# A change to a kernel

A Trainium2 kernel in raw Bass. Each change is traced through the code before it is run; then its result is given, and at the end why.

## The inputs

From the reference program:

~~~python
kernel_name = 'mk_cond_resid_d4_seqx_r4_c012d0'
~~~

The reference program's inputs, by name, type and shape:

~~~text
x: float32 [64, 64, 512]
itok_B_0_15: int32 [64]
itok_B_0_6: int32 [64]
itok_Bx257_0_4111: int32 [64, 257]
itok_B_37_3939: int32 [64]
itok_B_0_7: int32 [64]
fside_8xS_0: float32 [8, 64]
L0_cond_W: float32 [16, 512, 512]
L0_cond_b: float32 [16, 512]
L1_cond_W: float32 [512, 512]
L1_cond_A: float32 [8, 16, 512]
L1_cond_Bm: float32 [8, 512, 16]
L1_cond_scalings: float32 [8]
L2_cond_Wq: float32 [512, 512]
L2_cond_Wk: float32 [256, 512]
L2_cond_Wv: float32 [256, 512]
L2_cond_Wo: float32 [512, 512]
L2_cond_q_norm_scale: float32 [64]
L2_cond_k_norm_scale: float32 [64]
L2_cond_k_blocks: float32 [4112, 4, 16, 64]
L2_cond_v_blocks: float32 [4112, 4, 16, 64]
L3_cond_weights: float32 [8, 64, 64]
~~~

## The kernel

This version passes the check below. Parts that the changes do not touch are left out, as marked.

~~~python
import concourse.bass as bass
from concourse import mybir
from contextlib import ExitStack
F32 = mybir.dt.float32
F32R = mybir.dt.float32r
I32 = mybir.dt.int32
ALU = mybir.AluOpType
ACT = mybir.ActivationFunctionType
AX = mybir.AxisListType
NB, T, D = 64, 64, 512
P = 128
DC = D // P
NP = NB // 2
NE, NA, RANK, NS = 16, 8, 16, 8
H, G, HD = 8, 4, 64
GP = G // 2
BLK, NSLOT, NBLK = 16, 257, 4112
WIN = 256
NK = WIN + T
KVD = 2 * G * HD
WSLOT = (WIN + T) // BLK + 1
WHALF = (WSLOT + 1) // 2
NWIN = 254
RUNS = T // BLK + 1
NRUN = NB * RUNS
REAL_COLS = (0, 12, 12 + RUNS * BLK, 12 + RUNS * BLK + NRUN, 13 + RUNS * BLK + NRUN)
REALS = REAL_COLS[4] + 2 * HD
PREP_STEP = NP - 22
MERGE_PARTS = 4
ROW_STEP = NP - 5
EPS = 1e-6
NONE = 60000
BIG = float(2.0 ** 100)
NEGLEN = WIN + WSLOT * BLK
BITS = 9
PAIR = 2
ROWLEN = NK + 2 ** BITS
KV_SLOTS = 8
KV_AHEAD = 2
KV_EARLY = 4
PACE = 3
PV_INCS = 1
WARM, WARM_X, WARM_T, WARM_Q, WARM_KEYS = 9, 6, 6, 24, 26
OWN = P
XT0 = 4 * DC * D
ROT0 = XT0 + 2 * DC * P
TAB0 = ROT0 + 3 * 12 * HD
CS0 = TAB0 + 2 * 2 * 4 * 32
def build(nc, a):
    ctx = ExitStack()
    with ctx:
        def sb(name, shape, dt=F32, scope=ctx):
            return scope.enter_context(nc.sbuf_tensor(name, shape, dt))
        def sem(name):
            return ctx.enter_context(nc.semaphore(name))
        old_pairs = a["kvrows"].rearrange("(q r) n -> q (r n)", r=PAIR)
        new_rows = nc.dram_tensor("new_rows", (NB * T, KVD), F32).ap()
        x2_dram = nc.dram_tensor("x2_dram", (NP, P, D), F32).ap()
        q_dram = nc.dram_tensor("q_dram", (NB, P, GP * P), F32).ap()
        writer = nc.dram_tensor("writer", (NBLK, BLK), I32).ap()
        tok_dram = nc.dram_tensor("tok_dram", (NB, RUNS * BLK), F32).ap()
        blk_dram = nc.dram_tensor("blk_dram", (NB, RUNS), F32).ap()
# ... lines 63 to 85 left out
        same = sb("same", [P, 3, NRUN])
# ... lines 87 to 123 left out
        with ExitStack() as first:
# ... lines 125 to 129 left out
            x1t_hi, x1t_lo, x2t_hi, x2t_lo = (sb(n, [P, DC, P], F32R, first) for n in ("x1t_hi", "x1t_lo", "x2t_hi", "x2t_lo"))
        q_in = sb("q_in", [P, 4, GP, P])
        wo_hi, wo_lo = (sb(n, [P, DC, D], F32R) for n in ("wo_hi", "wo_lo"))
        kt = sb("kt", [P, 2, GP, T + NK])
        big = sb("big", [P, 2 * 2 * G * NK])
        sm = big[:, 0:2 * G * NK].rearrange("p (s g n) -> p s g n", s=2, g=G)
        prob = big[:, 2 * G * NK:].rearrange("p (s n) -> p s n", s=2)
        mask = sb("mask", [P, 2, T + NK])
        neg_max = sb("neg_max", [P, 2, G])
        row_sum = sb("row_sum", [P, 2, G])
        recip = sb("recip", [P, 2, G])
        pt = sb("pt", [P, 2, 2, 2, P])
        pt2 = sb("pt2", [P, 2, P])
        ot_hi, ot_lo = (sb(n, [P, 2, DC, P], F32R) for n in ("ot_hi", "ot_lo"))
        x2_in, x3, x4 = x_in, bias_in, x1
        bd = sb("bd", [P, 2, P])
        sbias = sb("sbias", [P, 2, 1])
        ps = [ctx.enter_context(nc.psum_tensor(f"ps{i}", [P, 512], F32)) for i in range(8)]
        ps_l0, ps_t2, ps_t3, ps_t1, ps_q, ps_kv, ps_la, ps_l1 = ps
        ps_s, ps_kt, ps_pt, ps_pt2, ps_o, ps_x = ps[0:2], ps[2], ps[3:5], ps[5], ps[6], ps[7]
        ps_last, ps_mix = ps[0:2], ps[2:4]
        ld_ids, ld_small, ld_ident, ld_la, ld_w1, ld_lb, ld_wq, ld_wkv, ld_late, ld_wo = (sem(n) for n in (
            "ld_ids", "ld_small", "ld_ident", "ld_la", "ld_w1", "ld_lb", "ld_wq", "ld_wkv", "ld_late", "ld_wo"))
        cols_i, win_idx_ready, win_loaded = sem("cols_i"), sem("win_idx_ready"), sem("win_loaded")
        dv = sem("dv")
        pool_set, gains_ready = sem("pool_set"), sem("gains_ready")
        runs_stored, runs_loaded, none_stored = sem("runs_stored"), sem("runs_loaded"), sem("none_stored")
        merged_ready, writer_stored, table_loaded = sem("merged_ready"), sem("writer_stored"), sem("table_loaded")
        rows_ready, idx_t, idx_ready = sem("rows_ready"), sem("idx_t"), sem("idx_ready")
        ld_in = [sem(f"ld_in{i}") for i in range(2)]
        ld_xt = [sem(f"ld_xt{i}") for i in range(2)]
        ld_w0 = [sem(f"ld_w0{i}") for i in range(4)]
        ld_first, ld_rope = sem("ld_first"), sem("ld_rope")
        l0_done, t1_done, la_done, h_done = sem("l0_done"), sem("t1_done"), sem("la_done"), sem("h_done")
        t2_done, qkv_done, t3_done = sem("t2_done"), sem("qkv_done"), sem("t3_done")
        x1_ready, xam_ready, x2_ready = sem("x1_ready"), sem("xam_ready"), sem("x2_ready")
        ss_ready, ab_ready = sem("ss_ready"), sem("ab_ready")
        wo_hi_ready, wo_lo_ready, othi_ready = sem("wo_hi_ready"), sem("wo_lo_ready"), sem("othi_ready")
        w_hi_ready, w1_lo_ready, wqkv_lo_ready = sem("w_hi_ready"), sem("w1_lo_ready"), sem("wqkv_lo_ready")
        x1hi_ready, x1lo_ready, x2hi_ready, x2lo_ready = (sem(n) for n in ("x1hi_ready", "x1lo_ready", "x2hi_ready", "x2lo_ready"))
        x1t_ready, qt_ready, sqv_ready = sem("x1t_ready"), sem("qt_ready"), sem("sqv_ready")
        xb_ready, tab_ready, rms_a, rms_ready = sem("xb_ready"), sem("tab_ready"), sem("rms_a"), sem("rms_ready")
        rot_sum, rot_ready = sem("rot_sum"), sem("rot_ready")
        kv_done, sqk_ready, v_ready, k_last, q_last = (sem(n) for n in ("kv_done", "sqk_ready", "v_ready", "k_last", "q_last"))
        st_x2 = [sem(f"st_x2{i}") for i in range(2)]
        st_kv = [sem(f"st_kv{i}") for i in range(2)]
        st_q = [sem(f"st_q{i}") for i in range(2)]
        ld_q = [sem(f"ld_q{i}") for i in range(4)]
        ld_pair = [sem(f"ld_pair{i}") for i in range(2)]
        g_old = [sem(f"g_old{i}") for i in range(KV_SLOTS)]
        g_new = [sem(f"g_new{i}") for i in range(KV_SLOTS)]
        s_done, kt_done, pt_done, pv_done = sem("s_done"), sem("kt_done"), sem("pt_done"), sem("pv_done")
        wo_done, l3_done = sem("wo_done"), sem("l3_done")
        ld_mask = sem("ld_mask")
        mask_ready, sm_ready, recip_ready = sem("mask_ready"), sem("sm_ready"), sem("recip_ready")
        pt0_ready, pt1_ready, pt2_ready, ot_ready = sem("pt0_ready"), sem("pt1_ready"), sem("pt2_ready"), sem("ot_ready")
        x3_ready, x4_ready = sem("x3_ready"), sem("x4_ready")
        e_ready, kt_ready, prob_ready = sem("e_ready"), sem("kt_ready"), sem("prob_ready")
        st_out = [sem(f"st_out{i}") for i in range(2)]
        SMALL_DMAS = 2
        IN_DMAS = 5
        TOK_PARTS = 4
        PAIR_DMAS = 5
        def loop(eng, step, slots, first, end, last):
            for n in range(first):
                step(n, n // slots, n % slots)
            with eng.Fori(first // slots, last // slots) as j:
                for s in range(slots):
                    step(j * slots + s, j, s)
            for n in range(last, end):
                step(n, n // slots, n % slots)
        COLUMN_PARTS, WHOLE = ((0, D // 2), (D // 2, D)), ((0, D),)
        def is_last(pair):
            return isinstance(pair, int) and pair == NP - 1
        def on(n, lag, count):
            return not isinstance(n, int) or 0 <= n - lag < count
        def wait(eng, semaphore, value):
            if not isinstance(value, int) or value > 0:
                eng.wait_ge(semaphore, value)
        waits_passed = {"pool": sem("pool_waits_passed"), "dve": sem("dve_waits_passed")}
        def wait_alone(eng, name, semaphore, value):
            wait(eng, semaphore, value)
            if not isinstance(value, int):
                eng.sem_inc(waits_passed[name], 1)
        block = ctx.enter_context(nc.Block())
        @block.sync
        def _(sp):
# ... lines 217 to 304 left out
            for s in range(2):
                sp.dma_start(mask[:, s, 0:T], a["own"]).then_inc(ld_mask, 16)
                sp.dma_start(mask[:, s, NK:], a["own"]).then_inc(ld_mask, 16)
            def load_queries(b, s):
                wait(sp, s_done, b * G - 3 * G if not isinstance(b, int) or b >= 4 else 0)
                if isinstance(b, int) and b == NB - 2:
                    sp.wait_ge(st_q[1], NP // 2 * 16)
                sp.dma_start(q_in[:, s, :, :].rearrange("p g m -> p (g m)"),
                             q_dram[bass.ds(b, 1)].rearrange("o p n -> (o p) n")).then_inc(ld_q[s], 16)
            for b in range(2):
                load_queries(b, b)
            def phase_two(b, j, s):
                if on(b, -2, NB):
                    load_queries(b + 2, (s + 2) % 4)
                if s % 2 == 0 and on(b, 6, NB):
                    k, t = (b // 2 if isinstance(b, int) else j * 2 + s // 2) - 3, 1 - s // 2
                    for i, (n0, n1) in enumerate(COLUMN_PARTS if is_last(k) else WHOLE):
                        sp.wait_ge(x4_ready, k + 1 + i)
                        sp.dma_start(a["out"][bass.ds(k, 1), :, n0:n1].rearrange("o p d -> (o p) d"), x4[:, t, n0:n1]).then_inc(st_out[t], 16)
                if s % 2 == 0 and on(b, 2, NB):
                    k, t = (b // 2 if isinstance(b, int) else j * 2 + s // 2) - 1, 1 - s // 2
# ... lines 326 to 334 left out
            for t in range(2):
                sp.wait_ge(st_out[t], (NP // 2 + (len(COLUMN_PARTS) - 1 if t == (NP - 1) % 2 else 0)) * 16)
                sp.wait_ge(st_kv[t], NP // 2 * 16)
            sp.wait_ge(writer_stored, 48)
            sp.wait_ge(none_stored, 16)
        @block.gpsimd
        def _(pool):
# ... lines 342 to 347 left out
            def store_writers():
                pool.wait_ge(none_stored, 16)
                pool.wait_ge(merged_ready, 1)
                for m in range(3):
                    n = P if m < 2 else NB
                    pool.indirect_dma_start(out=writer, out_offset=bass.IndirectOffsetOnAxis(ap=wr_idx[0:n, m:m + 1], axis=0),
                                            in_=merged_i[0:n, m, :], in_offset=None,
                                            bounds_check=NBLK - 1, oob_is_err=False).then_inc(writer_stored, 16)
            def load_writers(w0, w1):
                pool.wait_ge(writer_stored, 48)
                pool.wait_ge(cols_i, 1)
                for w in range(w0, min(w1, WHALF)):
                    pool.indirect_dma_start(out=table_i[:, w, :], out_offset=None, in_=writer,
                                            in_offset=bass.IndirectOffsetOnAxis(ap=win_both[:, w:w + 1], axis=0)).then_inc(
                                                table_loaded, 16)
            def sum_x_bias(k, j, s):
                pool.wait_ge(ld_in[s], IN_DMAS * 16 * (j + 1) - (2 * 16 if isinstance(s, int) and s == 0 else 0))
                nc.gpsimd.tensor_tensor(xb[:, s, :], x_in[:, s, :], bias_in[:, s, :], ALU.add).then_inc(xb_ready, 1)
            SIDE = {PREP_STEP + 3 * MERGE_PARTS: store_writers}
# ... lines 367 to 398 left out
            def gather_old(b):
                s = b % KV_SLOTS
                if b >= KV_SLOTS:
                    pool.wait_ge(pv_done, PV_INCS * (b - KV_SLOTS + 1))
                if s == ROT0 // (3 * KVD) and b < KV_SLOTS:
                    pool.wait_ge(q_last, 1)
                n = b - KV_AHEAD - PACE + 1
                if n >= 0:
                    pool.wait_ge(s_done, G * n + 2)
                pool.indirect_dma_start(out=kv[:, s, 0:PAIR, :].rearrange("p c n -> p (c n)"), out_offset=None, in_=old_pairs,
                                        in_offset=bass.IndirectOffsetOnAxis(ap=idx[:, b, 0:1], axis=0)).then_inc(g_old[s], 16)
            def gather_first():
                pool.wait_ge(idx_ready, 1)
                pool.wait_ge(l0_done, NP)
                for b in range(KV_EARLY):
                    gather_old(b)
            SIDE[NP - 1] = gather_first
            loop(pool, phase_one, 2, 4, NP + 1, PREP_STEP)
            def last_pow(g0, g1, count):
                t = (NP - 1) % 2
                pool.wait_ge(ss_ready, count)
                nc.gpsimd.tensor_tensor(rms[:, t, g0:g1], ss[:, t, g0:g1], neg_half[:, g0:g1], ALU.pow).then_inc(rms_ready, 1)
# ... lines 421 to 427 left out
            def gather_new(b):
                s = b % KV_SLOTS
                n = b - PACE
                if n == 0:
                    pool.wait_ge(s_done, G)
                if n > 0:
                    pool.wait_ge(pt_done, 3 * n)
                pool.indirect_dma_start(out=kv[0:OWN, s, 2, :], out_offset=None, in_=new_rows,
                                        in_offset=bass.IndirectOffsetOnAxis(ap=idx[0:OWN, b, 3:4], axis=0)).then_inc(g_new[s], 16)
                pool.wait_ge(g_old[s], 16 * (b // KV_SLOTS + 1))
                for c in range(2):
                    if n >= 0 and c == 0:
                        pool.wait_ge(kt_done, 2 * n + 4)
                    if n == -1 and c == 1:
                        pool.wait_ge(s_done, 1)
                    if n >= 0 and c == 1:
                        pool.wait_ge(prob_ready, G * n + 2)
# ... lines 445 to 455 left out
        def _(pe):
            def keep_warm(count):
                for _ in range(count):
                    nc.tensor.transpose(ps_l0[:, 0:P], ident[:, :], ident[:, :])
            def warm_up(count):
                for _ in range(count):
                    nc.tensor.matmul(ps_l1[:, 0:P], none_i[:, 0:P].bitcast(F32), none_i[:, P:2 * P].bitcast(F32), start=True, stop=True)
            def experts(k, j, s):
# ... lines 464 to 472 left out
                for c in range(DC):
# ... lines 474 to 476 left out
                    for h in range(2):
                        last = nc.tensor.matmul(ps_l0[T * h:T * h + T, :], xt[:, s, c, T * h:T * h + T],
                                                w0[:, 2 * s + h, c * D:(c + 1) * D], start=(c == 0), stop=(c == DC - 1))
                last.then_inc(l0_done, 1)
                if isinstance(k, int) and k == 0:
                    warm_up(WARM_X)
            def transpose_x2(k, r):
                pe.wait_ge(x2_ready, k)
                wait(pe, x2lo_ready, k - 1)
                for c in range(DC):
                    last = nc.tensor.transpose(ps_t2[:, c * P:(c + 1) * P], x2[:, r, c * P:(c + 1) * P], ident[:, :])
                last.then_inc(t2_done, 1)
            def project_inputs(k):
                if isinstance(k, int) and k == NP:
# ... lines 491 to 493 left out
                    for ps_out, n0, done in ((ps_kv, D, kv_done), (ps_q, 0, qkv_done)):
                        for x_part, w_part in ((x2t_hi, wqkv_hi), (x2t_hi, wqkv_lo), (x2t_lo, wqkv_hi)):
                            if x_part is x2t_lo:
                                pe.wait_ge(x2lo_ready, k)
                            for c in range(DC):
                                last = nc.tensor.matmul(ps_out[:, :], x_part[:, c, :], w_part[:, c, n0:n0 + D],
                                                        start=(c == 0 and x_part is x2t_hi and w_part is wqkv_hi),
                                                        stop=(c == DC - 1 and x_part is x2t_lo))
                        last.then_inc(done, 1)
                elif on(k, 1, NP):
                    pe.wait_ge(x2hi_ready, k)
# ... lines 505 to 516 left out
                    for ps_out, n0 in ((ps_q, 0), (ps_kv, D)):
# ... lines 518 to 521 left out
                        for c in range(DC):
                            last = nc.tensor.matmul(ps_out[:, :], x2t_hi[:, c, :], wqkv_lo[:, c, n0:n0 + D], start=False, stop=(c == DC - 1))
                    last.then_inc(qkv_done, 1)
            def transpose_queries(k, s):
                if isinstance(k, int) and k == NP + 1:
                    pe.wait_ge(q_last, 1)
                else:
                    pe.wait_ge(rot_ready, k - 1)
                wait(pe, qt_ready, k - 2)
                for c in range(DC):
                    last = nc.tensor.transpose(ps_t3[:, c * P:(c + 1) * P], q_rot[:, s, c * P:(c + 1) * P], ident[:, :])
                last.then_inc(t3_done, 1)
            def phase_one(k, j, s):
                r = 1 - s
# ... lines 536 to 544 left out
                if isinstance(k, int) and k == NP - 1:
                    pe.wait_ge(rows_ready, 1)
                    pe.wait_ge(xam_ready, NP - 1)
                    for c in range(2):
                        nc.tensor.transpose(ps_la[:, (1 + c) * P:(2 + c) * P], rows[0][:, c:WIN:PAIR], ident[:, :])
                    nc.tensor.transpose(ps_la[:, P + WIN:], rows[0][:, WIN:WIN + P], ident[:, :]).then_inc(idx_t, 1)
                if on(k, 2, NP) and not (isinstance(k, int) and k == NP):
                    transpose_queries(k, s)
                if on(k, 0, NP):
# ... lines 554 to 557 left out
                    for c in range(DC):
                        last = nc.tensor.transpose(ps_t1[:, c * P:(c + 1) * P], x1[:, s, c * P:(c + 1) * P], ident[:, :])
                    last.then_inc(t1_done, 1)
                    if isinstance(k, int) and k == 0:
                        warm_up(WARM_T)
# ... lines 563 to 568 left out
                if on(k, 0, NP):
# ... lines 570 to 575 left out
                    for c in range(DC):
                        last = nc.tensor.matmul(ps_la[:, 0:P], lora_a[:, c, :], x1t[:, c, :], start=(c == 0), stop=(c == DC - 1))
                    last.then_inc(la_done, 1)
                    wait(pe, x2_ready, k)
                    if isinstance(k, int) and k == 0:
# ... lines 581 to 584 left out
                    for x_part, w_part in ((x1t_hi, w1_hi), (x1t_hi, w1_lo), (x1t_lo, w1_hi)):
                        for c in range(DC):
                            nc.tensor.matmul(ps_l1[:, :], x_part[:, c, :], w_part[:, c, :],
                                             start=(c == 0 and x_part is x1t_hi and w_part is w1_hi), stop=False)
                    pe.wait_ge(xam_ready, k + 1)
                    if isinstance(k, int) and k == 0:
                        pe.wait_ge(ld_lb, 16)
                    nc.tensor.matmul(ps_l1[:, :], xam[:, s, :], lora_b[:, :], start=False, stop=True).then_inc(h_done, 1)
            loop(pe, phase_one, 2, 4, NP + 2, NP - 2)
            pe.wait_ge(idx_ready, 1)
# ... lines 595 to 597 left out
            pe.wait_ge(qt_ready, NP)
            own_kt = ps_kt[:, 0:T + NK].rearrange("p (n t) -> p n t", t=T)[:, 0::5, :]
            def transpose_keys(b, j, s, p):
                if p == 0:
                    pe.wait_ge(g_old[s], 16 * (j + 1))
                    pe.wait_ge(g_new[s], 48 * (j + 1))
                wait(pe, kt_ready, 2 * b + p)
                for c in range(2):
                    nc.tensor.transpose(ps_kt[:, T + c * P:T + (c + 1) * P], kv[:, s, c, p * P:(p + 1) * P], ident[:, :])
                last = nc.tensor.transpose(own_kt, kv[:, s, 2, p * P:(p + 1) * P], ident[:, :])
                last.then_inc(kt_done, 1)
            keep_warm(WARM_KEYS)
            for p in range(GP):
                transpose_keys(0, 0, 0, p)
            def phase_two(b, j, s):
                r = (s - 1) % KV_SLOTS
                first_half, second_half = s % 2 == 1 and on(b, 3, NB), s % 2 == 0 and on(b, 4, NB)
                pair = (b // 2 if isinstance(b, int) else j * (KV_SLOTS // 2) + s // 2) - (1 if s % 2 else 2)
                pair_s = (s // 2 + s % 2) % 2
                def scores(g):
                    wait(pe, sm_ready, G * b + g - 1)
                    if g % 2 == 0:
                        pe.wait_ge(kt_ready, 2 * b + g // 2 + 1)
                    if g == 0:
                        pe.wait_ge(ld_q[s % 4], 16 * (j * 2 + s // 4 + 1))
                    r0, k0 = HD * (g % 2), T * (1 - g % 2)
                    nc.tensor.matmul(ps_s[g % 2][:, 0:NK], q_in[r0:r0 + HD, s % 4, g // 2, :], kt[r0:r0 + HD, s % 2, g // 2, k0:k0 + NK],
                                     start=True, stop=True).then_inc(s_done, 1)
                def transpose_probs():
                    for p, copied in ((0, pt0_ready), (1, pt1_ready)):
                        pe.wait_ge(prob_ready, G * b - G + 2 * p + 2)
                        wait(pe, copied, b - 1)
                        for q in range(2):
                            for c in range(2):
                                last = nc.tensor.transpose(ps_pt[p][:, (q * 2 + c) * P:(q * 2 + c + 1) * P],
                                                           prob[:, r % 2, (5 * p + 3 * q + c) * P:(5 * p + 3 * q + c + 1) * P], ident[:, :])
                        last.then_inc(pt_done, 1)
                    wait(pe, pt2_ready, b - 1)
                    for p in range(GP):
                        last = nc.tensor.transpose(ps_pt2[:, p * P:(p + 1) * P], prob[:, r % 2, (5 * p + 2) * P:(5 * p + 3) * P], ident[:, :])
                    last.then_inc(pt_done, 1)
                def values():
                    pe.wait_ge(pt0_ready, b)
                    pe.wait_ge(pt1_ready, b)
                    pe.wait_ge(pt2_ready, b)
                    wait(pe, ot_ready, b - 1)
                    for p in range(GP):
                        for c in range(2):
                            for q in range(2):
                                v0 = G * HD + (2 * p + q) * HD
                                nc.tensor.matmul(ps_o[HD * q:HD * q + HD, p * P:(p + 1) * P], kv[:, r, c, v0:v0 + HD], pt[:, p, q, c, :],
                                                 start=(c == 0 and p == 0), stop=False, skip_group_check=True)
                    for p in range(GP):
                        for q in range(2):
                            v0 = G * HD + (2 * p + q) * HD
                            last = nc.tensor.matmul(ps_o[HD * q:HD * q + HD, p * P:(p + 1) * P], kv[T * q:T * q + T, r, 2, v0:v0 + HD],
                                                    pt2[T * q:T * q + T, p, :], start=False, stop=(p == GP - 1), skip_group_check=True)
                    last.then_inc(pv_done, 1)
                def project(chunks, out, n0=0, n1=D):
                    for c in chunks:
                        for n, (o_part, w_part) in enumerate(((ot_hi, wo_hi), (ot_hi, wo_lo), (ot_lo, wo_hi))):
                            last = nc.tensor.matmul(out[:, n0:n1], o_part[:, pair_s, c, :], w_part[:, c, n0:n1],
                                                    start=(c == 0 and n == 0), stop=(c == DC - 1 and n == 2))
                    return last
                if on(b, 0, NB):
                    scores(0)
                    scores(1)
                if on(b, -1, NB):
                    transpose_keys(b + 1, j + (s == KV_SLOTS - 1), (s + 1) % KV_SLOTS, 0)
                behind_probs = isinstance(b, int) and b == NB
                if second_half and not behind_probs and not is_last(pair):
                    project(range(DC // 2, DC), ps_x).then_inc(wo_done, 1)
                if on(b, 1, NB):
                    transpose_probs()
                if second_half and behind_probs:
                    project(range(DC // 2, DC), ps_x).then_inc(wo_done, 1)
                if on(b, 0, NB):
                    scores(2)
                    scores(3)
                if first_half:
                    pe.wait_ge(ot_ready, 2 * pair + 2)
                    if isinstance(b, int) and b == 3:
                        pe.wait_ge(wo_hi_ready, 1)
                        pe.wait_ge(wo_lo_ready, DC)
                    if is_last(pair):
                        for i, (n0, n1) in enumerate(COLUMN_PARTS):
                            project(range(DC), ps_last[i], n0, n1).then_inc(wo_done, 1)
                    else:
                        wait(pe, x4_ready, pair)
                        project(range(DC // 2), ps_x)
                if on(b, -1, NB):
                    transpose_keys(b + 1, j + (s == KV_SLOTS - 1), (s + 1) % KV_SLOTS, 1)
                if behind_probs:
                    values()
                if second_half:
                    pe.wait_ge(ld_pair[pair_s], PAIR_DMAS * 16 * (j * 2 + s // 4))
                    for i, (n0, n1) in enumerate(COLUMN_PARTS if is_last(pair) else WHOLE):
                        pe.wait_ge(x3_ready, pair + 1 + i)
                        nc.tensor.matmul((ps_mix[i] if is_last(pair) else ps_x)[:, n0:n1], bd[:, pair_s, :], x3[:, pair_s, n0:n1],
                                         start=True, stop=True).then_inc(l3_done, 1)
                if on(b, 1, NB) and not behind_probs:
                    values()
            loop(pe, phase_two, KV_SLOTS, KV_SLOTS, NB + 3, NB - KV_SLOTS)
        @block.scalar
        def _(act):
            act.dma_start(numbers[:, :], a["numbers"]).then_inc(ld_small, 16)
            act.dma_start(reals[:, :], a["reals"]).then_inc(ld_small, 16)
            act.wait_ge(ld_w1, 16)
            nc.scalar.activation(w1_hi[:, :, :], w1_stage, ACT.Copy).then_inc(w_hi_ready, 1)
            def copy_queries(k, j, s):
                act.wait_ge(t3_done, k - 1)
                wait(act, st_q[s], 16 * j - 16)
                nc.scalar.activation(q_t[:, s, :, :, :], ps_t3[:, :].rearrange("p (c h t) -> p h c t", c=DC, h=2),
                                     ACT.Copy).then_inc(qt_ready, 1)
            def store_queries(k, s):
                act.wait_ge(qt_ready, k - 1)
                act.dma_start(q_dram[bass.ds(k * 2 - 4, 2)].rearrange("h p n -> p h n"),
                              q_t[:, s, :, :, :].rearrange("p h c t -> p h (c t)")).then_inc(st_q[s], 16)
            def phase_one(k, j, s):
                r = 1 - s
                if on(k, 1, NP):
                    act.wait_ge(t2_done, k)
                    wait(act, qkv_done, k - 1)
                    nc.scalar.activation(x2t_hi[:, :, :].rearrange("p c t -> p (c t)"), ps_t2[:, :], ACT.Copy).then_inc(x2hi_ready, 1)
                if on(k, 2, NP) and not (isinstance(k, int) and k == NP):
                    copy_queries(k, j, s)
                if on(k, 0, NP):
# ... lines 725 to 758 left out
            phase_one(NP + 1, (NP + 1) // 2, (NP + 1) % 2)
            def copy_keys(b, s, p):
                act.wait_ge(kt_done, 2 * b + p + 1)
                wait(act, s_done, G * b - G if not isinstance(b, int) or b >= 2 else 0)
                nc.scalar.activation(kt[:, s % 2, p, :], ps_kt[:, 0:T + NK], ACT.Copy).then_inc(kt_ready, 1)
            for p in range(GP):
                copy_keys(0, 0, p)
            def phase_two(b, j, s):
                def exps(g):
                    act.wait_ge(sm_ready, G * b + g + 1)
                    wait(act, pt_done, 3 * b - 3)
                    nc.scalar.activation(prob[:, s % 2, g * NK:(g + 1) * NK], sm[:, s % 2, g, :], ACT.Exp, bias=neg_max[:, s % 2, g:g + 1],
                                         scale=-1.0, accum_out=row_sum[:, s % 2, g:g + 1]).then_inc(e_ready, 1)
                def copy_second():
                    act.wait_ge(pt_done, 3 * b - 1)
                    wait(act, pv_done, b - 1)
                    nc.scalar.activation(pt[:, 1, :, :, :].rearrange("p q c t -> p (q c t)"), ps_pt[1][:, :], ACT.Copy).then_inc(pt1_ready, 1)
                def copy_own():
                    act.wait_ge(pt_done, 3 * b)
                    nc.scalar.activation(pt2[:, :, :].rearrange("p q t -> p (q t)"), ps_pt2[:, 0:GP * P], ACT.Copy).then_inc(pt2_ready, 1)
                if on(b, 0, NB):
                    exps(0)
                    exps(1)
                if on(b, -1, NB):
                    copy_keys(b + 1, s + 1, 0)
                if on(b, 1, NB):
                    copy_second()
                    copy_own()
                if on(b, 0, NB):
                    exps(2)
                    exps(3)
                if on(b, -1, NB):
                    copy_keys(b + 1, s + 1, 1)
                if on(b, 1, NB):
                    pair = (b - 1) // 2 if isinstance(b, int) else j * 2 + (s - 1) // 2
                    h = (s - 1) % 2
                    act.wait_ge(pv_done, b)
                    wait(act, wo_done, pair - 1)
                    nc.scalar.activation(ot_hi[:, ((s - 1) % 4) // 2, :, T * h:T * h + T],
                                         ps_o[:, 0:2 * P].rearrange("p (c t) -> p c t", c=2 * GP), ACT.Copy).then_inc(othi_ready, 1)
            loop(act, phase_two, 4, 4, NB + 1, NB - 4)
        @block.vector
        def _(dve):
            chain = [0]
            def link(ins):
                chain[0] += 1
                ins.then_inc(dv, 1)
                dve.wait_ge(dv, chain[0])
            V = nc.vector
# ... lines 808 to 841 left out
            def take_tables():
                dve.wait_ge(win_loaded, 32)
                link(V.tensor_copy(win_f[:, :, :], win_i[:, :, :]))
                link(V.tensor_copy(win_both[NB:P, :], win_i[NB:P, 0, 0:WHALF]))
                link(V.tensor_copy(win_both[0:NB, 0:WSLOT - WHALF], win_i[0:NB, 0, WHALF:]))
                link(V.tensor_copy(win_both[0:NB, WSLOT - WHALF:], win_i[0:NB, 0, WSLOT - 1:]))
                V.tensor_copy(scol[:, 5:6], scol[:, 3:4]).then_inc(cols_i, 1)
                for m in range(3):
                    for h in range(2 if m < 2 else 1):
                        link(V.tensor_copy(run_col[T * h:T * h + T, m:m + 1], win_f[T * h:T * h + T, 1, 2 * m + h:2 * m + h + 1]))
            def merge_runs(m, part):
                n = P if m < 2 else NB
                if part == 0:
                    dve.wait_ge(runs_loaded, (1 + TOK_PARTS) * 16)
                    count_later(m, n)
                for o in range(BLK * part // MERGE_PARTS, BLK * (part + 1) // MERGE_PARTS):
                    link(V.tensor_tensor_reduce(later[0:n, :], same[0:n, m, :], tok_row[0:n, :, o], 1.0, 0.0, ALU.mult, ALU.max,
                                                accum_out=merged[0:n, m, o:o + 1]))
                if part == MERGE_PARTS - 1:
                    name_writers(m, n)
            def count_later(m, n):
                link(V.tensor_scalar(same[0:n, m, :], blk_row[0:n, :], run_col[0:n, m:m + 1], None, ALU.is_equal))
                link(V.scalar_tensor_tensor(later[0:n, :], run_row[0:n, :], fcols[0:n, R0 + m:R0 + m + 1], same[0:n, m, :],
                                            ALU.is_gt, ALU.mult, accum_out=cnt[0:n, m:m + 1]))
            def name_writers(m, n):
                link(V.scalar_tensor_tensor(wr_idx[0:n, m:m + 1], cnt[0:n, m:m + 1], 8192.0, run_col[0:n, m:m + 1], ALU.mult, ALU.add))
                link(V.tensor_scalar(merged2[0:n, m, :], merged[0:n, m, :], 0.0, NONE + 1.0, ALU.is_equal, ALU.mult))
                link(V.scalar_tensor_tensor(merged_i[0:n, m, :], merged[0:n, m, :], -1.0, merged2[0:n, m, :], ALU.add, ALU.add))
                if m == 2:
                    V.tensor_copy(scol[:, 6:7], scol[:, 3:4]).then_inc(merged_ready, 1)
            def make_rows():
                link(V.memset(rows[0][:, NEGLEN:], 0.0))
                link(V.tensor_scalar(win_f[:, 0, :], win_f[:, 0, :], float(BLK), None, ALU.mult))
                link(V.tensor_tensor(rows[0][0:NB, WIN:NEGLEN].rearrange("p (w o) -> p w o", o=BLK),
                                     win_f[0:NB, 0, :].unsqueeze(2).to_broadcast([NB, WSLOT, BLK]),
                                     mrow[0:NB, 0:BLK].unsqueeze(1).to_broadcast([NB, WSLOT, BLK]), ALU.add))
                dve.wait_ge(table_loaded, 16 * WHALF)
                link(V.tensor_copy(rows[0][NB:P, WIN:WIN + WHALF * BLK], table_i[NB:P, :, :].rearrange("p w o -> p (w o)")))
                link(V.tensor_copy(rows[0][NB:P, WIN + WHALF * BLK:NEGLEN],
                                   table_i[0:NB, 0:WSLOT - WHALF, :].rearrange("p w o -> p (w o)")))
                link(V.tensor_copy(rows[0][:, 0:WIN], rows[0][:, WIN:WIN + 1].to_broadcast([P, WIN])))
            def shift_rows(part):
                for i in range(3 * part, min(3 * part + 3, BITS - 1)):
                    n = BITS - 1 - i
                    size = NK + 2 ** n - 1
                    src, dst = rows[i % 2], rows[(i + 1) % 2]
                    link(V.tensor_tensor(shifted[:, 0:size], src[:, 2 ** n:2 ** n + size], src[:, 0:size], ALU.subtract))
                    link(V.scalar_tensor_tensor(dst[:, 0:size], shifted[:, 0:size], bits[:, n:n + 1], src[:, 0:size], ALU.mult, ALU.add))
                if part == 2:
                    link(V.tensor_tensor(shifted[:, 0:T], rows[0][:, WIN - 1:NK - 1], rows[0][:, WIN:NK], ALU.subtract))
                    link(V.scalar_tensor_tensor(rows[0][:, NK:NK + T], shifted[:, 0:T], bits[:, 0:1], rows[0][:, WIN:NK], ALU.mult, ALU.add))
                    V.tensor_copy(rows[0][:, WIN:NK], rows[0][:, NK:NK + T]).then_inc(rows_ready, 1)
            def take_indices():
                dve.wait_ge(idx_t, 1)
                tview = ps_la[:, P:].rearrange("p (c w b) -> p c w b", c=3, w=2)
                V.tensor_scalar(idx[:, :, 0], tview[:, 0, 0, :], 1.0 / PAIR, None, ALU.mult)
                for c in range(PAIR):
                    V.tensor_copy(idx[:, :, 1 + c], tview[:, c, 1, :])
                V.tensor_copy(idx[:, :, 3], tview[:, 2, 1, :]).then_inc(idx_ready, 1)
            def rotate_last(k, r):
# ... lines 902 to 906 left out
                for w, src, g0, n in ((1, ps_kv, 8, 4), (0, ps_q, 0, 8)):
                    g1 = g0 + n
                    dve.wait_ge(sqk_ready if w else sqv_ready, 1 if w else k)
                    link(V.tensor_reduce(ss[:, r, g0:g1], sq[:, g0:g1, :], AX.X, ALU.add))
                    V.tensor_scalar(ss[:, r, g0:g1], ss[:, r, g0:g1], 1.0 / HD, EPS, ALU.mult, ALU.add).then_inc(ss_ready, 1)
# ... lines 912 to 919 left out
                    link(V.tensor_tensor(rot[:, g0:g1, :], rot_a[:, g0:g1, :], rot_b[:, g0:g1, :], ALU.add))
                    dve.wait_ge(rms_ready, k if w else k + 1)
                    out = kv_out[:, r, 0:256] if w else q_rot[:, r, :]
                    V.tensor_tensor(out.rearrange("p (g d) -> p g d", d=HD), rot[:, g0:g1, :],
                                    rms[:, r, g0:g1].unsqueeze(2).to_broadcast([P, n, HD]), ALU.mult).then_inc(k_last if w else q_last, 1)
                V.tensor_copy(scol[:, 7:8], scol[:, 3:4]).then_inc(ab_ready, 1)
            SIDE = {2: take_tables, ROW_STEP: make_rows, NP - 1: take_indices}
# ... lines 927 to 931 left out
            def add_x1(k, s):
                dve.wait_ge(l0_done, k + 1)
                dve.wait_ge(xb_ready, k + 1)
                wait(dve, t1_done, k - 1)
                wait(dve, x2_ready, k - 1)
                V.tensor_tensor(x1[:, s, :], ps_l0[:, :], xb[:, s, :], ALU.add).then_inc(x1_ready, 1)
            def split_x2(k):
                dve.wait_ge(x2hi_ready, k)
                V.tensor_tensor(x2t_lo[:, :, :].rearrange("p c t -> p (c t)"), ps_t2[:, :],
                                x2t_hi[:, :, :].rearrange("p c t -> p (c t)").bitcast(F32), ALU.subtract).then_inc(x2lo_ready, 1)
            def split_inputs(i):
                dve.wait_ge(w_hi_ready, 2 + i)
                V.tensor_tensor(wqkv_lo[:, :, D * i:D * i + D], wqkv_stage[:, :, D * i:D * i + D],
                                wqkv_hi[:, :, D * i:D * i + D].bitcast(F32), ALU.subtract).then_inc(wqkv_lo_ready, 1)
            def phase_one(k, j, s):
# ... lines 947 to 971 left out
                elif on(k, 1, NP):
# ... lines 973 to 979 left out
                    for w, src, g0, n in ((0, ps_q, 0, 8), (1, ps_kv, 8, 4)):
# ... lines 981 to 984 left out
                        V.tensor_tensor(rot_b[:, g0:g0 + n, 0:32], u[:, :, 32:64], t[:, 2, :].unsqueeze(1).to_broadcast([P, n, 32]), ALU.mult)
                        last = V.tensor_tensor(rot_b[:, g0:g0 + n, 32:64], u[:, :, 0:32], t[:, 3, :].unsqueeze(1).to_broadcast([P, n, 32]),
                                               ALU.mult)
                    last.then_inc(ab_ready, 1)
                if on(k, 0, NP):
                    dve.wait_ge(h_done, k + 1)
# ... lines 991 to 994 left out
            def make_mask(b, s):
                wait(dve, sm_ready, G * b - G)
                V.tensor_copy(mask[:, s % 2, NK - 1:NK], beyond[:, bass.ds(b, 1)])
                V.tensor_scalar(mask[:, s % 2, T:NK - 1], iota[:, 0:WIN - 1], first_key[:, bass.ds(b, 1)], BIG,
                                ALU.is_lt, ALU.mult).then_inc(mask_ready, 1)
            dve.wait_ge(ld_late, 16)
            dve.wait_ge(ld_mask, 4 * 16)
            make_mask(0, 0)
            def phase_two(b, j, s):
                def copy_first():
                    dve.wait_ge(pt_done, 3 * b - 2)
                    wait(dve, pv_done, b - 1)
                    V.tensor_copy(pt[:, 0, :, :, :].rearrange("p q c t -> p (q c t)"), ps_pt[0][:, :]).then_inc(pt0_ready, 1)
                def split_outputs():
                    dve.wait_ge(othi_ready, b)
                    h, t = (s - 1) % 2, ((s - 1) % 4) // 2
                    V.tensor_tensor(ot_lo[:, t, :, T * h:T * h + T], ps_o[:, 0:2 * P].rearrange("p (c t) -> p c t", c=2 * GP),
                                    ot_hi[:, t, :, T * h:T * h + T].bitcast(F32), ALU.subtract).then_inc(ot_ready, 1)
                added, finished = s % 2 == 0 and on(b, 4, NB), s % 2 == 1 and on(b, 5, NB)
                pair, pair_s = (b // 2 if isinstance(b, int) else j * 2 + s // 2) - 2, s // 2
                def masked(g):
                    dve.wait_ge(s_done, G * b + g + 1)
                    wait_alone(dve, "dve", e_ready, G * b + g - 2 * G + 1)
                    k0 = T * (1 - g % 2)
                    V.tensor_tensor_reduce(sm[:, s % 2, g, :], ps_s[g % 2][:, 0:NK], mask[:, s % 2, k0:k0 + NK], 1.0, 3.0e38,
                                           ALU.add, ALU.min, accum_out=neg_max[:, s % 2, g:g + 1]).then_inc(sm_ready, 1)
                if on(b, 0, NB):
                    dve.wait_ge(mask_ready, b + 1)
                    masked(0)
                    masked(1)
                if finished:
                    wait(dve, st_out[pair_s], 16 * (j - 1))
                    for i, (n0, n1) in enumerate(COLUMN_PARTS if is_last(pair) else WHOLE):
                        dve.wait_ge(l3_done, pair + 1 + i)
                        dve.wait_ge(x3_ready, pair + 1 + i)
                        V.scalar_tensor_tensor(x4[:, pair_s, n0:n1], (ps_mix[i] if is_last(pair) else ps_x)[:, n0:n1], sbias[:, pair_s, 0:1],
                                               x3[:, pair_s, n0:n1], ALU.add, ALU.add).then_inc(x4_ready, 1)
                if on(b, 1, NB):
                    copy_first()
                if added:
                    dve.wait_ge(ld_pair[pair_s], PAIR_DMAS * 16 * j)
                    for i, (n0, n1) in enumerate(COLUMN_PARTS if is_last(pair) else WHOLE):
                        dve.wait_ge(wo_done, pair + 1 + i)
                        V.tensor_tensor(x3[:, pair_s, n0:n1], (ps_last[i] if is_last(pair) else ps_x)[:, n0:n1], x2_in[:, pair_s, n0:n1],
                                        ALU.add).then_inc(x3_ready, 1)
                if on(b, 0, NB):
                    masked(2)
                    masked(3)
                if on(b, 0, NB):
                    dve.wait_ge(e_ready, G * b + G)
                    wait(dve, prob_ready, G * b - G)
                    V.reciprocal(recip[:, s % 2, :], row_sum[:, s % 2, :]).then_inc(recip_ready, 1)
                    dve.wait_ge(recip_ready, b + 1)
                    for g in range(G):
                        V.tensor_scalar(prob[:, s % 2, g * NK:(g + 1) * NK], prob[:, s % 2, g * NK:(g + 1) * NK], recip[:, s % 2, g:g + 1], None,
                                        ALU.mult).then_inc(prob_ready, 1)
                if on(b, -1, NB):
                    make_mask(b + 1, s + 1)
                if isinstance(b, int) and b < 2:
                    dve.wait_ge(wo_hi_ready, 1)
                    for c in range(2 * b, 2 * b + 2):
                        V.tensor_tensor(wo_lo[:, c, :], wo_stage[:, c, :], wo_hi[:, c, :].bitcast(F32), ALU.subtract).then_inc(wo_lo_ready, 1)
# ... lines 1057 to 1059 left out
def kernel(x, itok_B_0_15, itok_B_0_6, itok_Bx257_0_4111, itok_B_37_3939, itok_B_0_7, fside_8xS_0, L0_cond_W, L0_cond_b,
# ... lines 1061 to 1065 left out
    A = np.ascontiguousarray
# ... lines 1067 to 1071 left out
    windows = np.lib.stride_tricks.sliding_window_view(padded, WSLOT, axis=1)
    wq = np.asarray(L2_cond_Wq).reshape(GP, 2, 2, HD, DC, P).transpose(5, 4, 0, 2, 1, 3)
    wo = np.asarray(L2_cond_Wo).reshape(D, GP, 2, 2, HD).transpose(2, 4, 1, 3, 0)
    kvrows = np.concatenate([np.asarray(t).transpose(0, 2, 1, 3).reshape(NBLK * BLK, G * HD)
                             for t in (L2_cond_k_blocks, L2_cond_v_blocks)], axis=1)
# ... lines 1077 to 1094 left out
    row = np.arange(P)
# ... lines 1096 to 1107 left out
    arrays.update({
# ... lines 1109 to 1115 left out
        "numbers": A(np.concatenate([np.tile(kvl, 2)[:, None], np.broadcast_to(kvl, (P, NB)),
# ... lines 1117 to 1123 left out
    aps = {n: nc.dram_tensor("in_" + n, v.shape, mybir.dt.from_np(v.dtype), kind="ExternalInput").ap() for n, v in arrays.items()}
    aps["out"] = nc.dram_tensor("out", (NP, P, D), F32, kind="ExternalOutput").ap()
# ... lines 1126 to 1129 left out
~~~

## The check

Each version is built for the chip and then run in the instruction-level simulator with its race detector on. The run must end, and the outputs must be finite and agree with the reference within bounds. A version can fail by a data race, a semaphore race, a deadlock, NaN or inf, wrong values, a read of memory that it has not written, or a refusal by the build. The simulator fills memory that was never written with NaN and refuses most reads of bytes that still belong to an earlier tile. The race detector takes semaphore waits and drains, with what follows from them, as order. Queue order serves between TensorE's matmuls and transposes, except in the row-tile case below; on another engine it does not order a compute instruction's write after an earlier compute instruction's read, whatever the distance. It also counts as data races, when nothing orders them, two engines on one PSUM bank and 32-partition quadrant, reads included; two matmuls from different row tiles of one tiling mode into one bank and quadrant; and two Pool instructions in which different Q7 cores both read or both write the same 16 partitions, the cores being counted from each operand's start partition. A wait on an engine's compute instruction covers its earlier compute instructions. Most reads of SBUF or PSUM bytes last written under another tensor's name are refused, padding included.

## Change 1, to the kernel above

~~~diff
--- before.py
+++ after.py
@@ -42,6 +42,7 @@
 PV_INCS = 1
 WARM, WARM_X, WARM_T, WARM_Q, WARM_KEYS = 9, 6, 6, 24, 26
 OWN = P
+BANK = 512
 XT0 = 4 * DC * D
 ROT0 = XT0 + 2 * DC * P
 TAB0 = ROT0 + 3 * 12 * HD
@@ -144,9 +145,12 @@
         x2_in, x3, x4 = x_in, bias_in, x1
         bd = sb("bd", [P, 2, P])
         sbias = sb("sbias", [P, 2, 1])
-        ps = [ctx.enter_context(nc.psum_tensor(f"ps{i}", [P, 512], F32)) for i in range(8)]
+        banks = ctx.enter_context(nc.psum_tensor("banks", [P, 8 * BANK], F32))
+        ps = [banks[:, BANK * i:BANK * (i + 1)] for i in range(8)]
         ps_l0, ps_t2, ps_t3, ps_t1, ps_q, ps_kv, ps_la, ps_l1 = ps
-        ps_s, ps_kt, ps_pt, ps_pt2, ps_o, ps_x = ps[0:2], ps[2], ps[3:5], ps[5], ps[6], ps[7]
+        ps_s = banks[:, 0:G * NK].rearrange("p (g n) -> p g n", g=G)
+        ps_kt, ps_pt, ps_pt2, ps_x = ps[3], ps[4:6], ps[6][:, 0:GP * P], ps[7]
+        ps_o = ps[6][:, GP * P:2 * GP * P]
         ps_last, ps_mix = ps[0:2], ps[2:4]
         ld_ids, ld_small, ld_ident, ld_la, ld_w1, ld_lb, ld_wq, ld_wkv, ld_late, ld_wo = (sem(n) for n in (
             "ld_ids", "ld_small", "ld_ident", "ld_la", "ld_w1", "ld_lb", "ld_wq", "ld_wkv", "ld_late", "ld_wo"))
@@ -614,15 +618,18 @@
                 first_half, second_half = s % 2 == 1 and on(b, 3, NB), s % 2 == 0 and on(b, 4, NB)
                 pair = (b // 2 if isinstance(b, int) else j * (KV_SLOTS // 2) + s // 2) - (1 if s % 2 else 2)
                 pair_s = (s // 2 + s % 2) % 2
-                def scores(g):
-                    wait(pe, sm_ready, G * b + g - 1)
-                    if g % 2 == 0:
-                        pe.wait_ge(kt_ready, 2 * b + g // 2 + 1)
-                    if g == 0:
-                        pe.wait_ge(ld_q[s % 4], 16 * (j * 2 + s // 4 + 1))
-                    r0, k0 = HD * (g % 2), T * (1 - g % 2)
-                    nc.tensor.matmul(ps_s[g % 2][:, 0:NK], q_in[r0:r0 + HD, s % 4, g // 2, :], kt[r0:r0 + HD, s % 2, g // 2, k0:k0 + NK],
-                                     start=True, stop=True).then_inc(s_done, 1)
+                def scores():
+                    pe.wait_ge(ld_q[s % 4], 16 * (j * 2 + s // 4 + 1))
+                    wait(pe, sm_ready, G * b)
+                    for g in range(G):
+                        if g % 2 == 0:
+                            pe.wait_ge(kt_ready, 2 * b + g // 2 + 1)
+                        r0, k0 = HD * (g % 2), T * (1 - g % 2)
+                        cuts = [g * NK] + [n for n in range(BANK, G * NK, BANK) if g * NK < n < (g + 1) * NK] + [(g + 1) * NK]
+                        for n0, n1 in zip(cuts, cuts[1:]):
+                            last = nc.tensor.matmul(banks[:, n0:n1], q_in[r0:r0 + HD, s % 4, g // 2, :],
+                                                    kt[r0:r0 + HD, s % 2, g // 2, k0 + n0 - g * NK:k0 + n1 - g * NK], start=True, stop=True)
+                        last.then_inc(s_done, 1)
                 def transpose_probs():
                     for p, copied in ((0, pt0_ready), (1, pt1_ready)):
                         pe.wait_ge(prob_ready, G * b - G + 2 * p + 2)
@@ -633,6 +640,7 @@
                                                            prob[:, r % 2, (5 * p + 3 * q + c) * P:(5 * p + 3 * q + c + 1) * P], ident[:, :])
                         last.then_inc(pt_done, 1)
                     wait(pe, pt2_ready, b - 1)
+                    wait(pe, ot_ready, b - 1)
                     for p in range(GP):
                         last = nc.tensor.transpose(ps_pt2[:, p * P:(p + 1) * P], prob[:, r % 2, (5 * p + 2) * P:(5 * p + 3) * P], ident[:, :])
                     last.then_inc(pt_done, 1)
@@ -660,20 +668,18 @@
                                                     start=(c == 0 and n == 0), stop=(c == DC - 1 and n == 2))
                     return last
                 if on(b, 0, NB):
-                    scores(0)
-                    scores(1)
-                if on(b, -1, NB):
-                    transpose_keys(b + 1, j + (s == KV_SLOTS - 1), (s + 1) % KV_SLOTS, 0)
+                    scores()
                 behind_probs = isinstance(b, int) and b == NB
                 if second_half and not behind_probs and not is_last(pair):
                     project(range(DC // 2, DC), ps_x).then_inc(wo_done, 1)
+                if on(b, -1, NB):
+                    transpose_keys(b + 1, j + (s == KV_SLOTS - 1), (s + 1) % KV_SLOTS, 0)
                 if on(b, 1, NB):
                     transpose_probs()
                 if second_half and behind_probs:
                     project(range(DC // 2, DC), ps_x).then_inc(wo_done, 1)
-                if on(b, 0, NB):
-                    scores(2)
-                    scores(3)
+                if on(b, -1, NB):
+                    transpose_keys(b + 1, j + (s == KV_SLOTS - 1), (s + 1) % KV_SLOTS, 1)
                 if first_half:
                     pe.wait_ge(ot_ready, 2 * pair + 2)
                     if isinstance(b, int) and b == 3:
@@ -685,8 +691,6 @@
                     else:
                         wait(pe, x4_ready, pair)
                         project(range(DC // 2), ps_x)
-                if on(b, -1, NB):
-                    transpose_keys(b + 1, j + (s == KV_SLOTS - 1), (s + 1) % KV_SLOTS, 1)
                 if behind_probs:
                     values()
                 if second_half:
@@ -776,10 +780,13 @@
                 def copy_own():
                     act.wait_ge(pt_done, 3 * b)
                     nc.scalar.activation(pt2[:, :, :].rearrange("p q t -> p (q t)"), ps_pt2[:, 0:GP * P], ACT.Copy).then_inc(pt2_ready, 1)
+                keys_lead = s % 2 == 1
+                if keys_lead and on(b, -1, NB):
+                    copy_keys(b + 1, s + 1, 0)
                 if on(b, 0, NB):
                     exps(0)
                     exps(1)
-                if on(b, -1, NB):
+                if not keys_lead and on(b, -1, NB):
                     copy_keys(b + 1, s + 1, 0)
                 if on(b, 1, NB):
                     copy_second()
@@ -1013,15 +1020,11 @@
                 added, finished = s % 2 == 0 and on(b, 4, NB), s % 2 == 1 and on(b, 5, NB)
                 pair, pair_s = (b // 2 if isinstance(b, int) else j * 2 + s // 2) - 2, s // 2
                 def masked(g):
-                    dve.wait_ge(s_done, G * b + g + 1)
+                    dve.wait_ge(s_done, G * b + (2 if g == 0 else G))
                     wait_alone(dve, "dve", e_ready, G * b + g - 2 * G + 1)
                     k0 = T * (1 - g % 2)
-                    V.tensor_tensor_reduce(sm[:, s % 2, g, :], ps_s[g % 2][:, 0:NK], mask[:, s % 2, k0:k0 + NK], 1.0, 3.0e38,
+                    V.tensor_tensor_reduce(sm[:, s % 2, g, :], ps_s[:, g, :], mask[:, s % 2, k0:k0 + NK], 1.0, 3.0e38,
                                            ALU.add, ALU.min, accum_out=neg_max[:, s % 2, g:g + 1]).then_inc(sm_ready, 1)
-                if on(b, 0, NB):
-                    dve.wait_ge(mask_ready, b + 1)
-                    masked(0)
-                    masked(1)
                 if finished:
                     wait(dve, st_out[pair_s], 16 * (j - 1))
                     for i, (n0, n1) in enumerate(COLUMN_PARTS if is_last(pair) else WHOLE):
@@ -1029,7 +1032,13 @@
                         dve.wait_ge(x3_ready, pair + 1 + i)
                         V.scalar_tensor_tensor(x4[:, pair_s, n0:n1], (ps_mix[i] if is_last(pair) else ps_x)[:, n0:n1], sbias[:, pair_s, 0:1],
                                                x3[:, pair_s, n0:n1], ALU.add, ALU.add).then_inc(x4_ready, 1)
-                if on(b, 1, NB):
+                if on(b, 0, NB):
+                    dve.wait_ge(mask_ready, b + 1)
+                    masked(0)
+                    masked(1)
+                if s % 2 == 0 and on(b, 0, NB):
+                    masked(2)
+                if s % 2 == 1 and on(b, 1, NB):
                     copy_first()
                 if added:
                     dve.wait_ge(ld_pair[pair_s], PAIR_DMAS * 16 * j)
@@ -1037,8 +1046,11 @@
                         dve.wait_ge(wo_done, pair + 1 + i)
                         V.tensor_tensor(x3[:, pair_s, n0:n1], (ps_last[i] if is_last(pair) else ps_x)[:, n0:n1], x2_in[:, pair_s, n0:n1],
                                         ALU.add).then_inc(x3_ready, 1)
+                if s % 2 == 0 and on(b, 1, NB):
+                    copy_first()
+                if s % 2 == 1 and on(b, 0, NB):
+                    masked(2)
                 if on(b, 0, NB):
-                    masked(2)
                     masked(3)
                 if on(b, 0, NB):
                     dve.wait_ge(e_ready, G * b + G)
~~~

### Trace

1. Hunks in order.
- `BANK = 512`: a new constant.
- PSUM becomes one tensor `banks` [128, 4096] fp32, and `ps[i]` are slices of it. `ps_s` is columns 0:1280 as four groups of 320. `ps_kt` moves to bank 3 and `ps_pt` to banks 4 and 5. `ps_pt2` is bank 6 columns 0:256, `ps_o` is bank 6 columns 256:512, and `ps_x` stays in bank 7.
- `scores()` issues all four groups behind one `sm_ready >= G*b` wait, cut at bank edges, with one `s_done` increment per group.
- `transpose_probs` gains `wait(pe, ot_ready, b - 1)`.
- PE order: scores, second-half project, keys p=0, probs, keys p=1, first-half project.
- ACT: `copy_keys(b+1, s+1, 0)` moves ahead of `exps(0)` on odd s.
- DVE: `masked` waits for `s_done` at `G*b+2` or `G*b+G` and reads `ps_s[:, g, :]`. The `finished` block moves ahead of `masked(0)`. `masked(2)` and `copy_first` are reordered by parity.

2. Space and shapes. 4096 fp32 columns are 16 KiB per partition, which is the eight banks of the old layout. NK = 256 + 64 = 320 and G*NK = 1280. `range(512, 1280, 512)` gives 512 and 1024. The cuts per group:
- g=0: [0,320], bank 0.
- g=1: [320,512] in bank 0 and [512,640] in bank 1.
- g=2: [640,960], bank 1.
- g=3: [960,1024] in bank 1 and [1024,1280] in bank 2.

Every matmul output stays inside one bank. For g=1, k0 = 0 and the `kt` slices are 0:192 and 192:320. For g=0, k0 = 64 and the slice is 64:384, inside T + NK = 384. Each matmul has `start=True, stop=True`, so clearing a bank's written-bits loses no running sum. `masked(1)` and `masked(3)` now read across a bank edge. The Trainium skill, Advanced Engine Details and Errata, states that trn2 allows one instruction to read several banks.

3. Row tiles in `scores()`. Do two row tiles now write one bank with no order between them? `r0 = HD * (g % 2)`, so g=0 and g=2 take `q_in[0:64, ...]` and `kt[0:64, ...]`, while g=1 and g=3 take partitions 64:128. These are two row tiles of 64 rows with the same shape of stationary operand, and each output covers all 128 partitions. In the old code `ps_s[g % 2]` gave row tile 0 bank 0 and row tile 64 bank 1, so they never shared a bank.

4. Run b=0. `pe.wait_ge(ld_q[0], 16)` passes. `wait(pe, sm_ready, 0)` emits nothing. g=0 waits for `kt_ready >= 1`, then writes `banks[:, 0:320]` from row tile 0 and increments `s_done` to 1. For g=1, `g % 2 == 0` is false, so no wait is emitted and the next instruction writes `banks[:, 320:512]` from row tile 64. Both writes are in bank 0 and in all four quadrants. The PE never waits on `s_done`. The check does not count queue order across row tiles of one tiling mode that write one bank and quadrant. The Trainium skill, PSUM — Partial Sum Buffer, states that different row tiles cannot use one bank at the same time, that software must synchronise them, and that disjoint columns still collide. This pair is unordered on every schedule.

5. The same pattern repeats in bank 1. g=1 writes 512:640 from tile 64, and g=2 writes 640:960 from tile 0. Between them stands only `kt_ready >= 2*b + 2`. That increment comes from `copy_keys(b, s, 1)`, which follows `kt_done >= 2*b + 2`, a transpose issued before these scores, so it says nothing about g=1. g=3 then writes 960:1024 from tile 64 with no wait after g=2. For b=30 and b=63 the sequence is identical.

6. DVE reads against PE writes of the scores. `masked(0)` reads bank 0 after `s_done >= 4b+2`, which covers g=0 and g=1, the only writers of bank 0. `masked(1..3)` wait for `4b+4`, after all writes. The next round's scores wait for `sm_ready >= 4(b+1)`, the increment of `masked(3)` of round b. With b=1 that value is 8, reached after eight `masked` calls. This pair is closed both ways.

7. Bank 6, shared by `ps_pt2` and `ps_o`.
- Transposes into `ps_pt2` at step b wait for `ot_ready >= b-1`. That follows `split_outputs`, which waits for `othi_ready`, so both readers of `ps_o` from step b-1 are done. The call of `split_outputs` is in the left-out lines 1057 to 1059.
- `values()` writes `ps_o` after `pt2_ready >= b`, which follows ACT's `copy_own` read.
- `copy_own` of step b+1 waits for `pt_done >= 3(b+1)`, which is behind `ot_ready >= b`.
- `start=(c == 0 and p == 0)` clears the bits of bank 6 for quadrants 0-1 (q=0) and 2-3 (q=1). The p=1 columns 384:512 then overwrite at c=0 and add afterwards.
- The closing matmuls take `kv[T*q:T*q+T, ...]` from different row tiles, but they write `ps_o[0:64]` and `ps_o[64:128]`, which are disjoint quadrants.

No conflict appears here.

8. Aliases at the tail. `ps_last` is banks 0 and 1, and `ps_mix` is banks 2 and 3. Pair 31 projects at b=65 after `ot_ready >= 64`, which follows `pv_done` 64, `prob_ready` and `e_ready` of b=63, and so `masked(3)` of b=63. The last read of `ps_kt` in bank 3 is `copy_keys(63, ., 1)`, which `scores()` at b=63 waits for through `kt_ready >= 128`. Both aliases are free in time.

9. Handover from phase one. Bank 3 was `ps_t1` and bank 2 `ps_t3`. `pe.wait_ge(qt_ready, NP)` precedes phase two and covers bank 2. Bank 6 was `ps_la`, covered by `idx_ready` and `xam_ready`. The readers of `ps_t1`, `ps_q` and `ps_kv` are in lines left out.

10. A cycle of waits? Take b=4 (even). The PE runs scores, needing `kt_ready >= 10`. ACT gave that at the end of its step 3, after keys p=1 in PE step 3. The PE's keys(5,0) needs only `kt_ready >= 10` and the gathers. `transpose_probs` needs `prob_ready >= 16` from DVE step 3. Keys(5,1) needs `kt_ready >= 11`, which comes from ACT after `exps(0)` and `exps(1)`, and those need `masked(0)` and `masked(1)`, which need only `s_done`, `mask_ready` and old `e_ready`. Take b=5 (odd). `finished` needs `l3_done >= 1` from PE step 4, which needed `x3_ready >= 1` from DVE step 4. In step 4 `wo_done` came directly after scores. `copy_keys(6, ., 0)` waits for `kt_done >= 13` and `s_done >= 20`, both reachable. In `gather_new(6)`, n=3, and the waits `pt_done >= 9`, `kt_done >= 10` and `prob_ready >= 14` come from steps 3 and earlier. Its remaining lines are left out. The printed lines show no cycle.

11. Weighing. The space, the shapes, the bank 6 sharing and the wait graph close on printed lines. The writes of g=0 (row tile 0) and g=1 (row tile 64) into bank 0 have no semaphore between them. They occur at b=0, before any changed DVE or ACT access, and on every schedule. The bank 1 pairs follow right after. The forecast is a PSUM bank conflict between row tiles, reported as a data race.

Verdict before the run: it fails with a data race (chance of passing: 4 in 100).

### Result

The version failed with a data race.

~~~text
PsumBankConflict: PSUM bank conflict (core 0): PE WRITE(banks) and the earlier PE WRITE(banks) both use PSUM bank 0, partitions 0-31, and nothing orders them: the earlier instruction is PE instruction #2033 and engine PE is only synchronized with PE instructions through #2029. PSUM collision: two Tensor Engine matmuls from different row tiles (stationary operands at SBUF partitions 0 and 64, tiling mode 64x128) write the same PSUM bank quadrant (partitions 0-127 and 0-127) without ordering. The PE array runs different row tiles of one tiling mode concurrently; on trn2 this is NRT error 1004 (PSUM_COLLISION) at 4 or more fp32 columns per matmul and silently wrong sums at 1-2 columns.
Prior Instruction I-3978 :  PE Matmult wait:S[kt_ready]>=1 out=[dt.float32@banks_set:[[4096, 128], [1, 320]]] in=[dt.float32@kt_set+64:[[1536, 64], [1, 320]], dt.float32@q_in_set:[[1024, 64], [1, 128]]] start_tensor_calc=True stop_tensor_calc=True tile_size=(64, 128) tile_position=(0, 0)  update:S[s_done]++1
Current Instruction I-3979 :  PE Matmult out=[dt.float32@banks_set+320:[[4096, 128], [1, 192]]] in=[dt.float32@kt_set+98304:[[1536, 64], [1, 192]], dt.float32@q_in_set+65536:[[1024, 64], [1, 128]]] start_tensor_calc=True stop_tensor_calc=True tile_size=(64, 128) tile_position=(64, 0) 
~~~

## Trying a fix

Steps 4 and 5 found it: I-3978 (`tile_position=(0, 0)`) and I-3979 (`tile_position=(64, 0)`, offset 320) are the g=0 and g=1 writes in bank 0. Completion must separate g=0/1, g=1/2 and g=2/3; `s_done`, incremented by each group's last matmul, supplies it.

~~~diff
--- before.py
+++ after.py
@@ -623,4 +623,6 @@
                     wait(pe, sm_ready, G * b)
                     for g in range(G):
+                        if g > 0:
+                            pe.wait_ge(s_done, G * b + g)
                         if g % 2 == 0:
                             pe.wait_ge(kt_ready, 2 * b + g // 2 + 1)
~~~

Before group g, the wait for `s_done >= G*b + g` covers every earlier score matmul, so all three changes of row tile in banks 0 and 1 are ordered. Each counted increment is already issued, so no cycle arises, and no count changes. The remaining risk is a second fault behind the first: the bank 6 sharing, the reordered waits, or a phase-one reader in left-out lines. The printed lines show none, so passing is likely. Chance of passing: 80 in 100.

The patched version passed the check.

The run confirms that the three `s_done` waits close the bank 0 and bank 1 pairs; the patched version was not run on a chip. The patch cures the fault. It gives up overlap between matmuls of different row tiles inside `scores()`, including g=3's piece in bank 2, which no other row tile writes. The waits were tested together, so none is proven alone.

## Why change 1 failed

The rule comes from the message, and the Trainium skill, PSUM — Partial Sum Buffer, agrees with it: matmuls from different row tiles of one tiling mode must not write one bank and quadrant unordered, and queue order does not count between them. The original kernel was protected by `ps_s[g % 2]`, one bank per row tile.

A chip would be harmed too: that page gives error 1004 at four or more fp32 columns, and the two reported matmuls write far more.

The trace in hindsight. Step 4 decided it. One clause of step 11 is false: "before any changed DVE or ACT access". ACT's `copy_keys(0, 0, 0)` reads `ps_kt`, moved to bank 3, earlier, since the g=0 matmul waits on `kt_ready >= 1`. The bank 1 pairs of step 5 were not reported; the patched version orders them. Steps 7, 9 and 10 rested partly on left-out lines. The patch leaves the bank 6 sharing, the handover and the order outside `scores()` as they were, so its pass supports those steps for the simulator only.

To carry over. When matmul outputs are repacked across PSUM banks, list for each bank the start partitions of the stationary operands that write it. Writes from two row tiles of one tiling mode into one bank and quadrant must be ordered by completion, for example through a semaphore wait, even on disjoint columns.
